# A change to a kernel

A Trainium2 kernel in Tile for eight cores. Each change is traced through the code before it is run; then its result is given, and at the end why.

## The inputs

From the reference program:

~~~python
kernel_name = 'mk_conv_seq_d2_conv_nchw512_2d7994'
~~~

The reference program's inputs, by name, type and shape, before any split over the cores:

~~~text
x: bfloat16 [8, 512, 32, 32]
L0_conv_gn_w: bfloat16 [512]
L0_conv_gn_b: bfloat16 [512]
L0_conv_qkv_w: bfloat16 [1536, 512]
L0_conv_out_w: bfloat16 [512, 512]
L0_conv_out_b: bfloat16 [512]
L1_conv_gn_scale: bfloat16 [512]
L1_conv_gn_bias: bfloat16 [512]
L1_conv_wq: bfloat16 [512, 512]
L1_conv_bq: bfloat16 [512]
L1_conv_wk: bfloat16 [512, 512]
L1_conv_bk: bfloat16 [512]
L1_conv_wv: bfloat16 [512, 512]
L1_conv_bv: bfloat16 [512]
L1_conv_wp: bfloat16 [512, 512]
L1_conv_bp: bfloat16 [512]
~~~

## The kernel

This version passes the check below.

~~~python
import concourse.bass as bass
import concourse.tile as tile
from concourse import mybir
from concourse.libnrt import PhysicalAddress, logical_to_physical_core_id, get_dma_mask_from_physical
BF = mybir.dt.bfloat16
F32 = mybir.dt.float32
I32 = mybir.dt.int32
ET = mybir.EngineType
ACT = mybir.ActivationFunctionType
OP = mybir.AluOpType
AX = mybir.AxisListType
C = 512
N = 1024
SCALE = float(C) ** -0.5
LO, HI = 1e-18, 1e18
def input_shard_spec():
    return {"x": (("core_a", "core_b", "hbm"), None, None, None)}
def kernel(tc, ins, outs):
    nc = tc.nc
    out = outs[0]
    ov = out.rearrange("b (t p) h w -> b p t (h w)", p=128)
    vcopy = nc.vector.tensor_copy
    acopy = nc.scalar.copy
    with tc.sbuf_pool(name="keep", bufs=1) as kp, tc.sbuf_pool(name="ptp", bufs=2) as ptp, \
            tc.sbuf_pool(name="small", bufs=3) as sm, \
            tc.psum_pool(name="psS", bufs=3) as psS, tc.psum_pool(name="psM", bufs=2) as psM, \
            tc.manual_schedule(engines={ET.PE}):
        l0_cm = tc.sbuf_pool(name="l0", bufs=1)
        lp0 = l0_cm.__enter__()
        def mm(dt=F32, n=512):
            return psM.tile([128, n], dt, tag="mm", name="mm")
        def st():
            return psS.tile([128, 2, 512], F32, tag="s", name="s")
        x = lp0.tile([128, 4, N], BF, name="x")
        xv = ins["x"][0].rearrange("(t p) h w -> p t (h w)", p=128)
        prg = lp0.tile([8, 128], BF, name="prg")
        prm = lp0.tile([24, 128], BF, name="prm")
        names = ["L0_conv_gn_w", "L0_conv_gn_b", "L0_conv_out_b", "L1_conv_gn_scale", "L1_conv_gn_bias",
                 "L1_conv_bq", "L1_conv_bv", "L1_conv_bp"]
        def load_row(dst, nm):
            nc.gpsimd.dma_start(out=dst, in_=ins[nm].rearrange("(t p) -> t p", p=128))
        for k in range(2):
            load_row(prg[4 * k:4 * k + 4, :], names[k])
        wT = lp0.tile([128, 3, 4, C], BF, name="wT")
        def load_qkv(t, heads):
            for hd in heads:
                r = hd * 192 + t * 64
                nc.sync.dma_start_transpose(out=wT[:, t, :, hd * 64:hd * 64 + 64], in_=ins["L0_conv_qkv_w"][r:r + 64, :])
        nc.scalar.preload_act_table_set("natural_log_exp_and_others")
        for eng, t in ((nc.sync, 0), (nc.scalar, 1), (nc.sync, 3), (nc.scalar, 2)):
            eng.dma_start(out=x[:, t, :], in_=xv[:, t, :])
        ident = kp.tile([128, 128], BF, name="ident")
        ident_f = kp.tile([128, 128], F32, name="ident_f")
        gmat = kp.tile([128, 8, 16], F32, name="gmat")
        nc.gpsimd.memset(ident_f[:], 1.0)
        nc.gpsimd.affine_select(out=ident_f[:], in_=ident_f[:], compare_op=OP.is_equal, fill=0.0, base=0,
                                pattern=[[-1, 128]], channel_multiplier=1)
        nc.gpsimd.tensor_copy(ident[:], ident_f[:])
        gmat2 = kp.tile([128, 8, 16], F32, name="gmat2")
        nc.gpsimd.memset(gmat[:], 1.0 / 16.0)
        nc.gpsimd.affine_select(out=gmat[:], in_=gmat[:], compare_op=OP.is_ge, fill=0.0, base=0,
                                pattern=[[-16, 8], [0, 16]], channel_multiplier=1)
        nc.gpsimd.affine_select(out=gmat[:], in_=gmat[:], compare_op=OP.is_ge, fill=0.0, base=15,
                                pattern=[[16, 8], [0, 16]], channel_multiplier=-1)
        nc.gpsimd.tensor_scalar(gmat2[:], gmat[:], 0.5, None, OP.mult)
        gm = [g[:].rearrange("p a b -> p (a b)") for g in (gmat, gmat2)]
        for k in range(6):
            load_row(prm[4 * k:4 * k + 4, :], names[k + 2])
        for t, heads in ((1, (0, 1)), (0, (0, 1)), (2, range(4)), (1, (2, 3)), (0, (2, 3)), (2, range(4, 8)),
                         (1, range(4, 8)), (0, range(4, 8))):
            load_qkv(t, heads)
        wq1 = lp0.tile([128, 4, C], BF, name="wq1")
        wk1 = lp0.tile([128, 4, C], BF, name="wk1")
        wv1 = lp0.tile([128, 4, C], BF, name="wv1")
        for tl, nm in ((wq1, "L1_conv_wq"), (wk1, "L1_conv_wk"), (wv1, "L1_conv_wv")):
            nc.sync.dma_start(out=tl[:], in_=ins[nm].rearrange("(t p) c -> p t c", p=128))
        woT = lp0.tile([128, 4, C], BF, name="woT")
        wpT = lp0.tile([128, 4, C], BF, name="wpT")
        for tl, nm in ((woT, "L0_conv_out_w"), (wpT, "L1_conv_wp")):
            nc.sync.dma_start_transpose(out=tl[:], in_=ins[nm][:, :])
        ones = kp.tile([128, 128], F32, name="ones")
        nc.gpsimd.memset(ones[:], 1.0)
        junk = kp.tile([128, N], BF, name="junk")
        def stats_dve(mv, t, src):
            n = src.free_size() // 512
            b6 = sm.tile([128, n, 6], F32, tag=f"b6{n}", name="b6", bufs=4)
            for k in range(n):
                nc.vector.bn_stats(b6[:, k, :], src[:, k * 512:k * 512 + 512])
            nc.vector.bn_aggr(mv[:, 0:2, t], b6[:])
            nc.vector.scalar_tensor_tensor(mv[:, 1, t:t + 1], mv[:, 0, t:t + 1], mv[:, 0, t:t + 1], mv[:, 1, t:t + 1],
                                           OP.mult, OP.add)
        def stats_act(mv, t, src, n):
            nc.scalar.activation(junk[:, 0:n], src, ACT.Identity, scale=1.0 / n, accum_out=mv[:, 0, t:t + 1])
            nc.scalar.activation(junk[:, 0:n], src, ACT.Square, scale=float(n) ** -0.5, accum_out=mv[:, 1, t:t + 1])
        def group_norm(mvs, eps, gw, gb, nm):
            gp = mm()
            for k, mv in enumerate(mvs):
                nc.tensor.matmul(gp[:, 0:8], lhsT=gm[len(mvs) - 1], rhs=mv[:].rearrange("p a b -> p (a b)"),
                                 start=k == 0, stop=k == len(mvs) - 1)
            g = sm.tile([128, 4], F32, name="g" + nm, tag="g")
            m2 = sm.tile([128, 4], F32, name="m2" + nm, tag="m2")
            nc.vector.tensor_copy(g[:], gp[:, 0:4])
            nc.vector.tensor_tensor(m2[:], g[:], gp[:, 0:4], OP.mult)
            var = sm.tile([128, 4], F32, name="var" + nm, tag="var")
            nc.vector.scalar_tensor_tensor(var[:], gp[:, 4:8], eps, m2[:], OP.add, OP.subtract)
            mw = sm.tile([128, 4], F32, name="mw" + nm, tag="mw")
            nc.vector.tensor_tensor(mw[:], g[:], pv[:, gw:gw + 4], OP.mult)
            rs = sm.tile([128, 4], F32, name="rs" + nm, tag="rs")
            nc.vector.tensor_scalar(var[:], var[:], eps, None, OP.max)
            nc.scalar.activation(rs[:], var[:], ACT.Ln)
            nc.scalar.activation(rs[:], rs[:], ACT.Exp, scale=-0.5)
            a = kp.tile([128, 4], F32, name="a" + nm)
            nc.vector.tensor_tensor(mw[:], rs[:], mw[:], OP.mult)
            nc.vector.tensor_tensor(a[:], rs[:], pv[:, gw:gw + 4], OP.mult)
            b = kp.tile([128, 4], F32, name="b" + nm)
            nc.vector.tensor_tensor(b[:], pv[:, gb:gb + 4], mw[:], OP.subtract)
            return a, b
        def normalize(dst, src, a, b, sl):
            for t in range(4):
                if t != 3:
                    nc.vector.tensor_scalar(dst[:, t, sl], src[:, t, sl], a[:, t:t + 1], b[:, t:t + 1], OP.mult, OP.add)
                else:
                    nc.scalar.activation(dst[:, t, sl], src[:, t, sl], ACT.Identity, scale=a[:, t:t + 1], bias=b[:, t:t + 1])
        H = [slice(0, 512), slice(512, 1024)]
        mv0 = kp.tile([128, 2, 4], F32, name="mv0")
        stats_act(mv0, 3, x[:, 3, :], N)
        for t in (0, 1, 2):
            stats_dve(mv0, t, x[:, t, :])
        pv = kp.tile([128, 32], F32, name="pv")
        pvb = kp.tile([128, 32], BF, name="pvb")
        G0W, G0B, O0B, G1W, G1B, BQ, BV, BP = [4 * k for k in range(8)]
        h0 = lp0.tile([128, 4, N], BF, name="h0")
        qT = lp0.tile([128, 4, N], BF, name="qT")
        kT = lp0.tile([128, 4, N], BF, name="kT")
        vA = lp0.tile([128, 8, 8, 65], BF, name="vA")
        nc.gpsimd.memset(vA[:, :, :, 64:65], 1.0)
        oN = lp0.tile([128, 4, 8, 128], BF, name="oN")
        oT = lp0.tile([128, 4, N], BF, name="oT")
        rinv0 = kp.tile([128, 8, 2, 4], F32, name="rinv0")
        def proj_qk(t, p, ih):
            dst = (qT, kT)[t]
            ps = mm()
            for ct in range(4):
                nc.tensor.matmul(ps[:], lhsT=wT[:, t, ct, p * 128:p * 128 + 128], rhs=h0[:, ct, H[ih]],
                                 start=ct == 0, stop=ct == 3)
            vcopy(dst[:, p, H[ih]], ps[:])
        def proj_v(jt, g):
            ps = mm(n=256)
            for ct in range(4):
                nc.tensor.matmul(ps[:], lhsT=h0[:, ct, jt * 128:jt * 128 + 128], rhs=wT[:, 2, ct, g * 256:g * 256 + 256],
                                 start=ct == 0, stop=ct == 3)
            vcopy(vA[:, jt, 4 * g:4 * g + 4, 0:64], ps[:].rearrange("p (h d) -> p h d", h=4))
        pts = {}
        def scores(p, ih, jts):
            if (p, ih) not in pts:
                pts[p, ih] = ptp.tile([128, 2, 8, 512], BF, tag="pt", name="pt")
            pt = pts[p, ih]
            ss = []
            for jt in jts:
                s = st()
                ss.append(s)
                for h in range(2):
                    nc.tensor.matmul(s[:, h, :], lhsT=kT[64 * h:64 * h + 64, p, jt * 128:jt * 128 + 128],
                                     rhs=qT[64 * h:64 * h + 64, p, H[ih]], start=True, stop=True)
            for s, jt in zip(ss, jts):
                nc.scalar.activation(pt[:, :, jt, :], s[:], ACT.Exp, scale=SCALE)
        def attend(p, ih, h):
            pt = pts[p, ih]
            hd = 2 * p + h
            ps = psM.tile([128, 4, 65], F32, tag="mm", name="av")
            for it in range(4):
                for jt in range(8):
                    nc.tensor.matmul(ps[:, it, :], lhsT=pt[:, h, jt, it * 128:it * 128 + 128],
                                     rhs=vA[:, jt, hd, :], start=jt == 0, stop=jt == 7)
            rv = rinv0[:, hd, ih, :]
            nc.vector.reciprocal(rv, ps[:, :, 64])
            nc.vector.tensor_tensor(oN[:, p, ih * 4:ih * 4 + 4, h * 64:h * 64 + 64], ps[:, :, 0:64],
                                    rv.unsqueeze(2).to_broadcast([128, 4, 64]), OP.mult)
        def otrans(p, ih):
            nc.sync.dma_start_transpose(out=oT[:, p, H[ih]].rearrange("c (t i) -> c t i", t=4),
                                        in_=oN[:, p, ih * 4:ih * 4 + 4, :].rearrange("i t c -> i (t c)"))
        def otrans_pe(p, ih):
            tp = psM.tile([128, 4, 128], BF, tag="mm", name="otp")
            for it in range(4):
                nc.tensor.transpose(tp[:, it, :], oN[:, p, ih * 4 + it, :], ident[:])
            vcopy(oT[:, p, H[ih]], tp[:].rearrange("p a b -> p (a b)"))
        A = kp.tile([128, 4, C], BF, name="A")
        BT = kp.tile([128, 4, C], BF, name="BT")
        def fold(dst, cts, l, r):
            ps = st()
            for u, ct in enumerate(cts):
                for o in range(4):
                    nc.tensor.matmul(ps[:, u, :], lhsT=l[:, o, ct * 128:ct * 128 + 128], rhs=r[:, o, :], start=o == 0, stop=o == 3)
            acopy(dst[:, cts[0]:cts[-1] + 1, :], ps[:, 0:len(cts), :])
        def fold_mm(dst, ct, l, r):
            ps = mm()
            for o in range(4):
                nc.tensor.matmul(ps[:], lhsT=l[:, o, ct * 128:ct * 128 + 128], rhs=r[:, o, :], start=o == 0, stop=o == 3)
            vcopy(dst[:, ct, :], ps[:])
        x1 = kp.tile([128, 4, N], BF, name="x1")
        mv1 = [kp.tile([128, 2, 4], F32, name=f"mv1_{k}") for k in range(2)]
        def out_proj(d, ih):
            ps = mm()
            for p in range(4):
                nc.tensor.matmul(ps[:], lhsT=woT[:, p, d * 128:d * 128 + 128], rhs=oT[:, p, H[ih]], start=p == 0, stop=p == 3)
            nc.vector.scalar_tensor_tensor(x1[:, d, H[ih]], ps[:], pv[:, O0B + d:O0B + d + 1], x[:, d, H[ih]], OP.add, OP.add)
            if d < 2 + ih:
                stats_act(mv1[ih], d, x1[:, d, H[ih]], 512)
            else:
                stats_dve(mv1[ih], d, x1[:, d, H[ih]])
        def check_sums():
            r = rinv0[:].rearrange("p a b c -> p (a b c)")
            ge = sm.tile([128, 64], F32, name="ge", bufs=1)
            nc.vector.tensor_scalar(ge[:], r, LO, None, OP.is_ge)
            cnt = sm.tile([128, 1], F32, name="cnt", bufs=1)
            nc.vector.scalar_tensor_tensor(ge[:], r, HI, ge[:], OP.is_le, OP.mult, accum_out=cnt[:])
            ps = mm()
            nc.tensor.matmul(ps[0:1, 0:1], lhsT=cnt[:], rhs=ones[:, 0:1], start=True, stop=True)
            flag = sm.tile([1, 1], I32, name="flag", bufs=1)
            nc.vector.tensor_scalar(flag[:], ps[0:1, 0:1], 8191.5, None, OP.is_lt)
            return flag
        def safe_attention():
            with tc.For_i(0, 4) as p:
                ks = sm.tile([128, N], BF, tag="pr", name="ks", bufs=4)
                vcopy(ks[:], kT[:, bass.ds(p, 1), :].rearrange("c a n -> c (a n)"))
                vs = sm.tile([128, 8, 2, 65], BF, name="vs", bufs=1)
                vcopy(vs[:], vA[:, :, bass.ds(p * 2, 2), :])
                with tc.For_i(0, N, 128) as i0:
                    qs = sm.tile([128, 128], BF, name="qs", bufs=1)
                    vcopy(qs[:], qT[:, bass.ds(p, 1), bass.ds(i0, 128)].rearrange("c a n -> c (a n)"))
                    on = sm.tile([128, 128], BF, name="on", bufs=1)
                    for h in range(2):
                        hs = slice(64 * h, 64 * h + 64)
                        s = st()
                        for u in range(2):
                            nc.tensor.matmul(s[:, u, :], lhsT=qs[hs, :], rhs=ks[hs, H[u]], start=True, stop=True)
                        sf = s[:].rearrange("p a b -> p (a b)")
                        nm = sm.tile([128, 1], F32, tag="nm", name="nm")
                        nc.vector.reduce_max(out=nm[:], in_=sf, axis=AX.X, negate=True)
                        nc.vector.tensor_scalar(nm[:], nm[:], SCALE, None, OP.mult)
                        e = sm.tile([128, N], BF, tag="pr", name="e", bufs=4)
                        nc.scalar.activation(e[:], sf, ACT.Exp, bias=nm[:], scale=SCALE)
                        tp = psM.tile([128, 8, 128], BF, tag="mm", name="etp")
                        for jt in range(8):
                            nc.tensor.transpose(tp[:, jt, :], e[:, jt * 128:jt * 128 + 128], ident[:])
                        eT = sm.tile([128, 8, 128], BF, tag="pr", name="eT", bufs=4)
                        vcopy(eT[:], tp[:])
                        o = mm()
                        for jt in range(8):
                            nc.tensor.matmul(o[:, 0:65], lhsT=eT[:, jt, :], rhs=vs[:, jt, h, :], start=jt == 0, stop=jt == 7)
                        rv = sm.tile([128, 1], F32, tag="rv", name="rv")
                        nc.vector.reciprocal(rv[:], o[:, 64:65])
                        nc.vector.tensor_scalar(on[:, hs], o[:, 0:64], rv[:], None, OP.mult)
                    tp = psM.tile([128, 4, 128], BF, tag="mm", name="otp")
                    nc.tensor.transpose(tp[:, 0, :], on[:], ident[:])
                    vcopy(oT[:, bass.ds(p, 1), bass.ds(i0, 128)].rearrange("c a n -> c (a n)"), tp[:, 0, :])
        bias1 = kp.tile([128, 8], F32, name="bias1")
        def fold_bias():
            ps = mm()
            vcopy(pvb[:], pv[:])
            for ct in range(4):
                for o in range(4):
                    nc.tensor.matmul(ps[:, ct:ct + 1], lhsT=wk1[:, o, ct * 128:ct * 128 + 128],
                                     rhs=pvb[:, BQ + o:BQ + o + 1], start=o == 0, stop=o == 3)
            for ct in range(4):
                for o in range(4):
                    nc.tensor.matmul(ps[:, 4 + ct:5 + ct], lhsT=wpT[:, o, ct * 128:ct * 128 + 128],
                                     rhs=pvb[:, BV + o:BV + o + 1], start=o == 0, stop=o == 3)
            vcopy(bias1[:], ps[:, 0:8])
            nc.vector.tensor_tensor(bias1[:, 4:8], bias1[:, 4:8], pv[:, BP:BP + 4], OP.add)
        def load_params(src, lo, n):
            pps = st()
            prm_f = pps[:].rearrange("p a b -> p (a b)").bitcast(BF)
            nc.tensor.transpose(prm_f[:, 0:n], src[:], ident[0:n, 0:n])
            vcopy(pv[:, lo:lo + n], prm_f[:, 0:n])
        warm = kp.tile([128, 512], BF, name="warm")
        nc.vector.memset(warm[:], 1.0)
        def warm_up(n):
            w = st()
            for _ in range(n):
                nc.tensor.matmul(w[:, 0, :], lhsT=warm[:, 0:128], rhs=warm[:], start=True, stop=True)
        load_params(prg, 0, 8)
        warm_up(6)
        a0, b0 = group_norm([mv0], 1e-5, G0W, G0B, "0")
        for ih in range(2):
            normalize(h0, x, a0, b0, H[ih])
        warm_up(6)
        proj_qk(1, 0, 0)
        proj_qk(0, 0, 0)
        proj_qk(1, 0, 1)
        def U(f, *a):
            return lambda: f(*a)
        def PK(t, p, ih):
            return 1.05, lambda: proj_qk(t, p, ih)
        def PV(jts, g):
            return [(0.53, U(proj_v, jt, g)) for jt in jts]
        def AT(p, ih):
            return [(1.1, U(attend, p, ih, h)) for h in range(2)] + [(0.0, U(otrans, p, ih))]
        fill = {
            (0, 0): [PK(0, 0, 1), (0.1, U(load_params, prm, 8, 24))] + PV(range(8), 0),
            (0, 1): [PK(1, 1, 0), PK(0, 1, 0)] + AT(0, 0) + PV(range(0, 2), 1),
            (1, 0): [PK(1, 1, 1), PK(0, 1, 1)] + AT(0, 1) + PV(range(2, 5), 1),
            (1, 1): [PK(1, 2, 0), PK(0, 2, 0)] + AT(1, 0) + PV(range(5, 8), 1),
            (2, 0): [PK(1, 2, 1), PK(0, 2, 1)] + AT(1, 1),
            (2, 1): [PK(1, 3, 0), PK(0, 3, 0)] + AT(2, 0),
            (3, 0): [PK(1, 3, 1), PK(0, 3, 1)] + AT(2, 1) + [(0.8, fold_bias)],
            (3, 1): [(1.05, U(fold_mm, A, 0, wq1, wk1))] + AT(3, 0),
        }
        for p in range(4):
            for ih in range(2):
                total = sum(c for c, _ in fill[p, ih])
                q = list(fill[p, ih])
                done = 0.0
                for k in range(4):
                    scores(p, ih, (2 * k, 2 * k + 1))
                    while q and (k == 3 or done + q[0][0] / 2 <= total * (k + 1) / 4):
                        c, f = q.pop(0)
                        done += c
                        f()
        fold(A, (1, 2), wq1, wk1)
        attend(3, 1, 0)
        attend(3, 1, 1)
        fold(A, (3,), wq1, wk1)
        flag = check_sums()
        otrans_pe(3, 1)
        unsafe = nc.values_load(flag[:], engines=(ET.PE, ET.DVE, ET.Activation, ET.Pool, ET.SP), min_val=0, max_val=1)
        with tc.If(unsafe > 0):
            safe_attention()
        for ih in range(2):
            for d in range(4):
                out_proj(d, ih)
        fold(BT, (0, 1), wv1, wpT)
        a1, b1 = group_norm(mv1, 1e-6, G1W, G1B, "1")
        h1 = kp.tile([128, 4, N], BF, name="h1")
        for ih in range(2):
            normalize(h1, x1, a1, b1, H[ih])
        fold(BT, (2, 3), wv1, wpT)
        l0_cm.__exit__(None, None, None)
        l1_cm = tc.sbuf_pool(name="l1", bufs=1, reuse_waits="tile")
        lp1 = l1_cm.__enter__()
        x1b = lp1.tile([128, 4, N], BF, name="x1b")
        for t in range(4):
            nc.gpsimd.tensor_scalar(x1b[:, t, :], x1[:, t, :], 1.0, bias1[:, 4 + t:5 + t], OP.mult, OP.add)
        q1 = lp1.tile([128, 4, N], BF, name="q1")
        v1 = lp1.tile([128, 8, C], BF, name="v1")
        y = lp1.tile([128, 4 * N], BF, name="y")
        p1 = ptp.tile([128, 8, N], BF, tag="pt", name="p1")
        land = lp1.tile([128, 7, 4 * N], BF, name="land")
        pr = {}
        def l1_q(ih, ct):
            ps = mm()
            for c in range(4):
                nc.tensor.matmul(ps[:], lhsT=A[:, c, ct * 128:ct * 128 + 128], rhs=h1[:, c, H[ih]], start=c == 0, stop=c == 3)
            nc.vector.tensor_scalar(q1[:, ct, H[ih]], ps[:], bias1[:, ct:ct + 1], SCALE, OP.add, OP.mult)
        def l1_s(it):
            s = st()
            for c in range(4):
                for u in range(2):
                    nc.tensor.matmul(s[:, u, :], lhsT=q1[:, c, it * 128:it * 128 + 128], rhs=h1[:, c, H[u]],
                                     start=c == 0, stop=c == 3)
            sf = s[:].rearrange("p a b -> p (a b)")
            nm = sm.tile([128, 1], F32, tag="nm", name="nm")
            nc.vector.reduce_max(out=nm[:], in_=sf, axis=AX.X, negate=True)
            pr[it] = sm.tile([128, N], BF, tag="pr", name="pr", bufs=4)
            l = sm.tile([128, 1], F32, tag="l", name="l")
            nc.scalar.activation(pr[it][:], sf, ACT.Exp, bias=nm[:], scale=1.0, accum_out=l[:])
            rv = sm.tile([128, 1], F32, tag="rv", name="rv")
            nc.vector.reciprocal(rv[:], l[:])
            nc.vector.tensor_scalar(pr[it][:], pr[it][:], rv[:], None, OP.mult)
        def l1_t(it):
            tp = (psS if it > 3 else psM).tile([128, 8, 128], BF, tag="s" if it > 3 else "mm", name="ptr")
            for jt in range(8):
                nc.tensor.transpose(tp[:, jt, :], pr[it][:, jt * 128:jt * 128 + 128], ident[:])
            (acopy if it in (4, 6) else vcopy)(p1[:, :, it * 128:it * 128 + 128], tp[:])
        def l1_v(jt):
            ps = st()
            for u in range(2):
                for c in range(4):
                    nc.tensor.matmul(ps[:, u, :], lhsT=h1[:, c, (jt + u) * 128:(jt + u) * 128 + 128], rhs=BT[:, c, :],
                                     start=c == 0, stop=c == 3)
            acopy(v1[:, jt:jt + 2, :], ps[:])
        pieces = []
        def l1_out(ct, k, lo, n):
            ps = psM.tile([128, k, n], F32, tag="mm", name="o")
            for u in range(k):
                for jt in range(8):
                    nc.tensor.matmul(ps[:, u, :], lhsT=v1[:, jt, (ct + u) * 128:(ct + u) * 128 + 128],
                                     rhs=p1[:, jt, lo:lo + n], start=jt == 0, stop=jt == 7)
            sl = slice(lo, lo + n)
            at = slice(lo * 4 + ct * n, lo * 4 + (ct + k) * n)
            nc.vector.tensor_tensor(y[:, at].rearrange("p (c n) -> p c n", c=k), ps[:], x1b[:, ct:ct + k, sl], OP.add)
            pieces.append((range(ct, ct + k), sl, at))
        for ct in range(4):
            l1_q(0, ct)
        for f in (U(l1_s, 0), U(l1_v, 0), U(l1_s, 1), U(l1_v, 2), U(l1_t, 0), U(l1_s, 2), U(l1_v, 4), U(l1_t, 1),
                  U(l1_s, 3), U(l1_v, 6), U(l1_t, 2), U(l1_q, 1, 0), U(l1_q, 1, 1), U(l1_q, 1, 2), U(l1_t, 3),
                  U(l1_q, 1, 3), U(l1_out, 0, 1, 0, 512), U(l1_out, 1, 1, 0, 512), U(l1_s, 4), U(l1_s, 5),
                  U(l1_out, 2, 1, 0, 512), U(l1_out, 3, 1, 0, 512), U(l1_t, 4), U(l1_s, 6), U(l1_t, 5), U(l1_s, 7),
                  U(l1_out, 0, 2, 512, 256), U(l1_t, 6), U(l1_out, 2, 1, 512, 256), U(l1_t, 7), U(l1_out, 3, 1, 512, 256),
                  U(l1_out, 0, 2, 768, 256), U(l1_out, 2, 1, 768, 256), U(l1_out, 3, 1, 768, 256)):
            f()
        with tc.collective(replica_groups=[list(range(8))], shared_outs=[land[:]], sems=len(pieces)) as cc:
            for arm in tc.SwitchCoreId([ET.Pool, ET.SP], n=128):
                rank = arm.logical % 8
                root = logical_to_physical_core_id(arm.logical - rank, arm.node_id_4)
                rpa = PhysicalAddress.from_phys(root, node_id=arm.node_id_4)
                if rank == 0:
                    cc.wait_entry_barrier(synchronizes=[land[:]])
                    n = sum(bin(get_dma_mask_from_physical(
                        logical_to_physical_core_id(arm.logical + r, arm.node_id_4), root)).count("1") for r in range(1, 8))
                    for s, (cts, sl, at) in enumerate(pieces):
                        nc.sync.dma_start(out=ov[0, :, cts.start:cts.stop, sl],
                                          in_=y[:, at].rearrange("p (c n) -> p c n", c=len(cts)))
                        cc.wait_inc(cc.sems[s], n, acquire=[land[:, :, at]])
                        w = (at.stop - at.start) // len(cts)
                        for u, c in enumerate(cts):
                            nc.sync.dma_start(out=ov[1:8, :, c, sl].rearrange("b p n -> p b n"),
                                              in_=land[:, :, at.start + u * w:at.start + u * w + w])
                else:
                    mask = get_dma_mask_from_physical(arm.pa.phys, root)
                    for s, (cts, sl, at) in enumerate(pieces):
                        cc.remote_dma(land[:, rank - 1, at], y[:, at], remote_sem=cc.sems[s],
                                      pid=rpa.pnc, routing_id=rpa.rid, dma_engine_mask=mask)
        l1_cm.__exit__(None, None, None)
~~~

## The check

Each version is built for the chip and then run in the instruction-level simulator with its race detector on. The run must end, and the outputs must be finite and agree with the reference within bounds. A version can fail by a data race, a semaphore race, a deadlock, NaN or inf, wrong values, a read of memory that it has not written, or a refusal by the build. The simulator fills memory that was never written with NaN and refuses most reads of bytes that still belong to an earlier tile. Tile gives a tile its slot at its first write; tiles of one tag take their slots in the order in which the code first writes them, while other ready work may be reordered; a deadlock over slots is found when the kernel is built.

## Change 1, to the kernel above

~~~diff
--- before.py
+++ after.py
@@ -81,14 +81,18 @@
         ones = kp.tile([128, 128], F32, name="ones")
         nc.gpsimd.memset(ones[:], 1.0)
         junk = kp.tile([128, N], BF, name="junk")
-        def stats_dve(mv, t, src):
+        def stats_dve(mv, t, src, act=False):
             n = src.free_size() // 512
             b6 = sm.tile([128, n, 6], F32, tag=f"b6{n}", name="b6", bufs=4)
             for k in range(n):
                 nc.vector.bn_stats(b6[:, k, :], src[:, k * 512:k * 512 + 512])
             nc.vector.bn_aggr(mv[:, 0:2, t], b6[:])
-            nc.vector.scalar_tensor_tensor(mv[:, 1, t:t + 1], mv[:, 0, t:t + 1], mv[:, 0, t:t + 1], mv[:, 1, t:t + 1],
-                                           OP.mult, OP.add)
+            if act:
+                nc.scalar.activation(mv[:, 1, t:t + 1], mv[:, 0, t:t + 1], ACT.Identity, scale=mv[:, 0, t:t + 1],
+                                     bias=mv[:, 1, t:t + 1])
+            else:
+                nc.vector.scalar_tensor_tensor(mv[:, 1, t:t + 1], mv[:, 0, t:t + 1], mv[:, 0, t:t + 1], mv[:, 1, t:t + 1],
+                                               OP.mult, OP.add)
         def stats_act(mv, t, src, n):
             nc.scalar.activation(junk[:, 0:n], src, ACT.Identity, scale=1.0 / n, accum_out=mv[:, 0, t:t + 1])
             nc.scalar.activation(junk[:, 0:n], src, ACT.Square, scale=float(n) ** -0.5, accum_out=mv[:, 1, t:t + 1])
@@ -125,7 +129,7 @@
         mv0 = kp.tile([128, 2, 4], F32, name="mv0")
         stats_act(mv0, 3, x[:, 3, :], N)
         for t in (0, 1, 2):
-            stats_dve(mv0, t, x[:, t, :])
+            stats_dve(mv0, t, x[:, t, :], t < 2)
         pv = kp.tile([128, 32], F32, name="pv")
         pvb = kp.tile([128, 32], BF, name="pvb")
         G0W, G0B, O0B, G1W, G1B, BQ, BV, BP = [4 * k for k in range(8)]
@@ -151,19 +155,18 @@
                                  start=ct == 0, stop=ct == 3)
             vcopy(vA[:, jt, 4 * g:4 * g + 4, 0:64], ps[:].rearrange("p (h d) -> p h d", h=4))
         pts = {}
-        def scores(p, ih, jts):
-            if (p, ih) not in pts:
-                pts[p, ih] = ptp.tile([128, 2, 8, 512], BF, tag="pt", name="pt")
-            pt = pts[p, ih]
+        def scores(batch):
             ss = []
-            for jt in jts:
+            for p, ih, jt in batch:
                 s = st()
                 ss.append(s)
                 for h in range(2):
                     nc.tensor.matmul(s[:, h, :], lhsT=kT[64 * h:64 * h + 64, p, jt * 128:jt * 128 + 128],
                                      rhs=qT[64 * h:64 * h + 64, p, H[ih]], start=True, stop=True)
-            for s, jt in zip(ss, jts):
-                nc.scalar.activation(pt[:, :, jt, :], s[:], ACT.Exp, scale=SCALE)
+            for s, (p, ih, jt) in zip(ss, batch):
+                if (p, ih) not in pts:
+                    pts[p, ih] = ptp.tile([128, 2, 8, 512], BF, tag="pt", name="pt")
+                nc.scalar.activation(pts[p, ih][:, :, jt, :], s[:], ACT.Exp, scale=SCALE)
         def attend(p, ih, h):
             pt = pts[p, ih]
             hd = 2 * p + h
@@ -296,27 +299,25 @@
             return [(0.53, U(proj_v, jt, g)) for jt in jts]
         def AT(p, ih):
             return [(1.1, U(attend, p, ih, h)) for h in range(2)] + [(0.0, U(otrans, p, ih))]
-        fill = {
-            (0, 0): [PK(0, 0, 1), (0.1, U(load_params, prm, 8, 24))] + PV(range(8), 0),
-            (0, 1): [PK(1, 1, 0), PK(0, 1, 0)] + AT(0, 0) + PV(range(0, 2), 1),
-            (1, 0): [PK(1, 1, 1), PK(0, 1, 1)] + AT(0, 1) + PV(range(2, 5), 1),
-            (1, 1): [PK(1, 2, 0), PK(0, 2, 0)] + AT(1, 0) + PV(range(5, 8), 1),
-            (2, 0): [PK(1, 2, 1), PK(0, 2, 1)] + AT(1, 1),
-            (2, 1): [PK(1, 3, 0), PK(0, 3, 0)] + AT(2, 0),
-            (3, 0): [PK(1, 3, 1), PK(0, 3, 1)] + AT(2, 1) + [(0.8, fold_bias)],
-            (3, 1): [(1.05, U(fold_mm, A, 0, wq1, wk1))] + AT(3, 0),
-        }
-        for p in range(4):
-            for ih in range(2):
-                total = sum(c for c, _ in fill[p, ih])
-                q = list(fill[p, ih])
-                done = 0.0
-                for k in range(4):
-                    scores(p, ih, (2 * k, 2 * k + 1))
-                    while q and (k == 3 or done + q[0][0] / 2 <= total * (k + 1) / 4):
-                        c, f = q.pop(0)
-                        done += c
-                        f()
+        def FA(ct):
+            return 1.05, lambda: fold_mm(A, ct, wq1, wk1)
+        fill = [PK(0, 0, 1), (0.1, U(load_params, prm, 8, 24))] + PV(range(8), 0)
+        fill += [PK(1, 1, 0), PK(0, 1, 0)] + AT(0, 0)
+        fill += [PK(1, 1, 1), PK(0, 1, 1)] + AT(0, 1) + PV(range(0, 2), 1)
+        fill += [PK(1, 2, 0), PK(0, 2, 0)] + AT(1, 0) + PV(range(2, 4), 1)
+        fill += [PK(1, 2, 1), PK(0, 2, 1)] + AT(1, 1) + PV(range(4, 8), 1)
+        fill += [PK(1, 3, 0), PK(0, 3, 0)] + AT(2, 0)
+        fill += [PK(1, 3, 1), PK(0, 3, 1)] + AT(2, 1) + [(0.8, fold_bias), FA(0)] + AT(3, 0)
+        total = sum(c for c, _ in fill)
+        tiles = [(p, ih, jt) for p in range(4) for ih in range(2) for jt in range(8)]
+        done, k = 0.0, 0
+        for n in [3] * 20 + [2, 2]:
+            scores(tiles[k:k + n])
+            k += n
+            while fill and (k == 64 or done + fill[0][0] / 2 <= total * k / 64):
+                c, f = fill.pop(0)
+                done += c
+                f()
         fold(A, (1, 2), wq1, wk1)
         attend(3, 1, 0)
         attend(3, 1, 1)
~~~

### Trace

**Step 1. The hunks.**
- Hunk 1: `stats_dve` gains `act`. When it is set, the final mean² + var goes to a ScalarE Identity activation on `mv[:, 1, t]`, with `scale` and `bias` as [128,1] pointers.
- Hunk 2: `mv0` statistics for t = 0 and 1 take that path; t = 2 stays on VectorE.
- Hunk 3: `scores` takes a batch of (p, ih, jt). It takes up to three `s` tiles (tag "s", three PSUM slots) and creates the `pt` tile (two slots) just before its first exp.
- Hunk 4: eight per-(p, ih) fill lists become one list paced over 64 tiles in batches of 3, the last two being 2. `fold_mm(A, 0, …)` moves ahead of `AT(3, 0)`.

**Step 2. Hunks 1 and 2.** Is the activation legal and equal in value? It computes func(scale*in+bias), that is mean·mean + var. All operands are fp32 [128,1] slices in SBUF. The Trainium skill's ScalarE page allows per-partition pointer operands for scale and bias. Output and bias are the same single element per partition, so the write follows the read of that element. `bn_aggr` writes both slots first, and Tile draws the VectorE-to-ScalarE dependency from the access. `group_norm` reads `mv0` later. This is sound.

**Step 3. Batch arithmetic.** `[3] * 20 + [2, 2]` gives 64, matching 4·2·8 tiles. Tile index = 16p + 8ih + jt. PSUM "s" has three slots and a batch takes three, with the exps emitted right after the matmuls. The next batch's first `s` waits on an exp of the previous batch, which needs nothing later on PE unless `pt` blocks it (Step 7).

**Step 4. Fill costs.** The cumulative end after each source line is:
- first line: 1.05 + 0.1 + 8·0.53 = 5.39
- AT(0,0) line: +4.3 = 9.69
- AT(0,1) line: +5.36 = 15.05
- AT(1,0) line: +5.36 = 20.41
- AT(1,1) line: +6.42 = 26.83
- AT(2,0) line: +4.3 = 31.13
- last line: 4.3 + 0.8 + 1.05 + 2.2 = 8.35, total 39.48

The threshold after k tiles is 39.48·k/64 = 0.616875k. An item is popped when its start plus half its cost is at or below that.

First trips: at k=3 the threshold is 1.85, so PK(0,0,1) (mid 0.525), `load_params` (1.10) and the first PV (1.415) pop. At k=6 it is 3.70, and PVs up to mid 3.535 pop.

**Step 5. Are q and k written before the scores that read them?** PE is under `manual_schedule`, so its order is code order, and a matmul emitted before the projection cannot see that projection's output. Check each first use:
- Tile 8 (0,1) in batch 6–8: PK(0,0,1) popped at k=3. Fine.
- Tile 16 (1,0) in batch 15–17: PK(1,1,0) mid 5.915 and PK(0,1,0) mid 6.965, both at or below 7.40 at k=12. Fine.
- Tile 20 (1,0, jt 4) in batch 18–20: PK(1,1,1) mid 10.215 ≤ 11.10 at k=18. Fine.
- Tile 24 (1,1): PK(0,1,1) mid 11.265 ≤ 12.95 at k=21. Fine.
- Tile 32 in batch 30–32: PK(0,2,0) mid 16.625 ≤ 16.656 at k=27. Fine.
- Tile 36 in batch 36–38: PK(1,2,1) mid 20.935 ≤ 22.21 at k=36. Fine.
- Tile 40 in batch 39–41: PK(0,2,1) mid 21.985 ≤ 22.21 at k=36. Fine.
- Tile 48 in batch 48–50: PK(1,3,0) 27.355 and PK(0,3,0) 28.405, both below 29.61 at k=48. Fine.
- Tile 52 (3,0, jt 4) in batch 51–53: it needs PK(1,3,1). That item starts at 31.13, so its mid is 31.655. The threshold at k=51 is 39.48·51/64 = 31.460625. Since 31.655 > 31.4606, it is not popped.

So after k=51 the loop pops attend(2,0,1) (mid 30.58) and otrans(2,0) (31.13 + 0), then stops. The next call is `scores(tiles[51:54])`, with tiles (3,0,3), (3,0,4) and (3,0,5). PK(1,3,1) pops only at k=54 (33.31).

**Step 6. What do tiles 52 and 53 read?** The stationary operand is `kT[64 * h:64 * h + 64, p, jt * 128:jt * 128 + 128]`, here `kT[…, 3, 512:768]`. The only writer of `kT[:, 3, 512:1024]` is `vcopy(dst[:, p, H[ih]], ps[:])` inside `proj_qk(1, 3, 1)`. The earlier PK(1,3,0) wrote columns 0–511 only. `kT` is a `bufs=1` tile in pool l0 with its own name, and no memset touches it. Could a dependency delay the matmul until the later copy? Tile orders accesses by trace order, so the later copy becomes a write-after-read behind the matmul. The read therefore takes never-written bytes on every schedule.

**Step 7. `pt` slots.** Is there a deadlock at build before that? Tile (2,0) is first written by the exp of tile 32, in batch 30–32, but attend(1,0,1) has mid 18.80 > 18.506 and pops at k=33. That exp waits for the PE work of attend(1,0,1), which follows the score matmuls of tile 32 and precedes batch 33. The attend needs `pts[1,0]`, `vA` and a "mm" slot, none of which depends on exp 32, so no cycle closes.

The others have the same shape:
- (2,1): attend(1,1,1) mid 24.16, popped at k=42.
- (3,0): attend(2,0,1), popped at k=51, before batch 51.
- (3,1), first written by tile 56 in batch 54–56: attend(2,1,*), popped at k=57.

Earlier, (1,0) follows attend(0,0,1) (9.14 ≤ 9.25), and (1,1) follows attend(0,1,1) (13.44 ≤ 14.81).

**Step 8. Other order.** attend(2,0) comes after the last PV of group 1 (mid 26.565). attend(3,0,*) (mids 37.83 and 38.93) follows the exps of tiles 48–55. `A` slices 0, 1–2 and 3 are each still written once. `fold_bias` follows `load_params(prm, …)`. None of these adds a fault.

**Step 9. Weighing.** One fault is certain: the score matmuls of tile (3, 0, 4) load `kT` columns 512–639 of pair 3 before any instruction writes them. The bytes are NaN fill, so NaN would follow in the exps; the read itself is met first. The waits over `pt` close without a cycle. The forecast is a failure on a read of unwritten memory, with NaN as the nearest alternative label.

Verdict before the run: it reads memory that it has not written, or goes out of bounds (chance of passing: 3 in 100).

### Result

The version read memory that it had not written, or went out of bounds.

~~~text
concourse.bass_interp.WorkerFailure: Worker process crashed during simulation: 1 (exit code 1), 2 (exit code 1), 3 (exit code 1), 4 (exit code 1), 5 (exit code 1), 6 (exit code 1), 7 (exit code 1), 8 (exit code 1)
Worker 1 raised RuntimeError: Attempt to read data for sbuf tensor kT_201 (id: 29) accessed memory that's uninitialized
(The other workers' errors are in this exception's `raised`, and on stderr.)
~~~

## Trying a fix

Steps 5 and 6 found this fault: the message's `kT_201` is `kT`, read by the score matmuls of tile 52 before `proj_qk(1, 3, 1)` writes columns 512 to 1023, since mid 31.655 exceeds the k=51 threshold 31.4606. Moving the projection before `AT(2, 0)` would delay `attend(2, 0, 1)`, so the pacing needs lead.

~~~diff
--- before.py
+++ after.py
@@ -315,5 +315,5 @@
             scores(tiles[k:k + n])
             k += n
-            while fill and (k == 64 or done + fill[0][0] / 2 <= total * k / 64):
+            while fill and (k == 64 or done + fill[0][0] / 2 <= total * (k + 1) / 64):
                 c, f = fill.pop(0)
                 done += c
~~~

At k=51 the threshold becomes 32.0775, above 31.655, so the missing projection precedes tile 52. Every other item pops no later than before, so the six `pt` slot handovers still close. No attend pops before its eight exps: `attend(2, 1, 0)`, mid 33.78, now pops at k=54, after tile 47. List order keeps `vA` writes ahead of their readers. No tile or slot is added. A hidden scheduling or numerical fault is the remaining risk. Chance of passing: 91 in 100.

The patched version passed the check.

The run confirms that `PK(1, 3, 1)` is now issued in time and that no second fault lay behind it for this check; the patched version was not run on a chip. It cures the fault and keeps every hunk. It gives up a little of the pacing, since items may pop a batch earlier, and still ties no item to its reader: a later change of costs could bring the slip back. A deadline per item in the `while fill` loop would be the firmer place.

## Why change 1 failed

The rule comes from the code: a `proj_qk` must be issued before the first `scores` that reads its columns. Before the change, `PK(1, 3, 1)` stood first in list (3, 0) and popped after the first pair of tiles, before jt 4. The single list ties no item to its reader, only to the summed cost. A chip would run the failing order and multiply stale bytes into the scores (not run).

The trace in hindsight. Step 5 decided it and step 6 named the buffer; both hold. Step 1 errs in a detail on which nothing turned: `fold_mm(A, 0, …)` did not move ahead of `AT(3, 0)`, since it already stood ahead of it in the old list (3, 1). The failing run shows that the program was built, so the `pt` waits of step 7 closed no cycle, and the read was stopped before any NaN was reported. Step 5 took PE order as code order from `manual_schedule`, which the printed code names but does not define; the message agrees with it. The pass of the patched version, which moves only the pacing, bears out that the pop at k = 51 was the fault, and shows that the statistics on ScalarE and the batches of three are sound under this check.

To carry over. When per-stage work lists are merged into one list paced by cost, compute for each producer the count at which it pops and compare it with the first batch that reads its output, including batches that straddle a half.
